# A change to a kernel

A Trainium2 kernel in raw Bass. Each change is traced through the code before it is run; then its result is given, and at the end why.

## The inputs

From the reference program:

~~~python
kernel_name = 'mk_xattn_ffn_d2_seqx_r2_e0c076'
~~~

The reference program's inputs, by name, type and shape:

~~~text
x: float32 [8, 512, 512]
ctx_1024: float32 [8, 77, 512]
mask_BxS2_ik0: int32 [8, 77]
L0_xattn_q_w: float32 [512, 512]
L0_xattn_q_b: float32 [512]
L0_xattn_k_w: float32 [512, 512]
L0_xattn_k_b: float32 [512]
L0_xattn_v_w: float32 [512, 512]
L0_xattn_v_b: float32 [512]
L0_ffn_packed_weight: int32 [65536]
L0_ffn_weight_scale: float32 [1]
L0_ffn_bias: float32 [512]
L1_xattn_Wq: float32 [512, 16, 64]
L1_xattn_bq: float32 [16, 64]
L1_xattn_Wk: float32 [512, 16, 64]
L1_xattn_bk: float32 [16, 64]
L1_xattn_Wv: float32 [512, 16, 64]
L1_xattn_bv: float32 [16, 64]
L1_xattn_Wo: float32 [16, 64, 512]
L1_xattn_bo: float32 [512]
L1_ffn_w_freq_real: float32 [512, 512]
L1_ffn_w_freq_imag: float32 [512, 512]
L1_ffn_bias: float32 [512]
~~~

## The kernel

This version passes the check below. Parts that the changes do not touch are left out, as marked.

~~~python
import numpy as np
import concourse.bass as bass
from concourse import mybir
from contextlib import ExitStack
F32 = mybir.dt.float32
F16 = mybir.dt.float16
BF16 = mybir.dt.bfloat16
I32 = mybir.dt.int32
ALU = mybir.AluOpType
ACT = mybir.ActivationFunctionType
AX = mybir.AxisListType
P = 128
B, S, D = 8, 512, 512
KEYS = 77
ROWS = B * KEYS
NT = S // P
ND = D // P
H0, H1 = 32, 64
D1 = 16 * H1
ND1 = D1 // P
# ... lines 21 to 24 left out
RC = (ROWS + P - 1) // P
# ... lines 26 to 52 left out
class Iteration:
    def __init__(self, i, present):
        self.i, self.present = i, present
        lag = {"W": -1, "X": 0, "Y": 1, "Z": 2}
        self.done = {s: (i - lag[s] if s in present else (0 if isinstance(i, int) and i < lag[s] else B)) for s in STAGES}
        self.order = [u for u in BANK_ORDER if u[0] in present]
        self.hi_order = [u for u in HI_ORDER if u[0] in present]
    def uses(self, listed):
        return [u for u in listed if u[0] in self.present]
    def total(self, per):
        out = 0
        for s in STAGES:
            if per.get(s):
                out = out + self.done[s] * per[s]
        return out
    def bank(self, *use):
        k = self.order.index(use)
        return k % 2, self.total(PER) + k
    def hi(self, *use):
        return self.total(PER_HI) + self.hi_order.index(use)
    def unit(self, stage, u):
        k = u + (8 if stage == "Y" and "X" in self.present else 0)
        return self.total({"X": 8, "Y": 8}) + k
def plan():
    return ([(-1, "W"), (0, "WX"), (1, "WXY")], (2, B - 1, "WXYZ"), [(B - 1, "XYZ"), (B, "YZ"), (B + 1, "Z")])
# ... lines 78 to 90 left out
def program(nc, x, ctxT, mask, wq0, bq0, wk0, bk0, wv0, bv0, packed, wscale, bf0,
            wq1, bq1, wk1, bk1, wv1, bv1, wo, bo, wf, bf1, dft, eye, out):
    scr_k0 = nc.dram_tensor("scr_k0", (P, B, 2 * ND * KEYS), F16, kind="Internal").ap()
    scr_k1 = nc.dram_tensor("scr_k1", (P, B, 2 * ND1 * KEYS), F16, kind="Internal").ap()
    scr_v0 = nc.dram_tensor("scr_v0", (RC * P, 4, 2 * G * H0), F16, kind="Internal").ap()
    scr_v1 = nc.dram_tensor("scr_v1", (RC * P, 4, 2 * G * H1), F16, kind="Internal").ap()
    keep = ExitStack()
    with keep:
# ... lines 99 to 102 left out
        k["wq1"] = sb(keep, "wq1_hl", [P, 2, ND, D1], F16)
        k["wo"] = sb(keep, "wo_hl", [P, 2, ND1, D], F16)
# ... lines 105 to 109 left out
        k["bq1"] = sb(keep, "bq1_s", [P, ND1], F32)
# ... lines 111 to 115 left out
        k["inv"] = sb(keep, "inv", [P, 16], F32)
        k["factor"] = sb(keep, "factor", [P, 8], F32)
# ... lines 118 to 120 left out
S_CTX, S_WK0, S_WV0, S_WK1A, S_WK1B, S_WV1A, S_WV1B, S_K0, S_V0, S_K1, S_V1, S_WF, S_WQ0, S_WQ1, S_WO, S_M = range(16)
F_E0, F_E1, F_PV0, F_OUT, F_WSC, F_A, F_KV = range(7)
class Chain:
    def __init__(self, dve, sem):
        self.dve, self.sem, self.count = dve, sem, Count()
    def __call__(self, ins):
        v = self.count.next()
        ins.then_inc(self.sem, 1)
        self.dve.wait_ge(self.sem, v)
def find_scale(dve, step, k, slot, allmax, allmax_ready, n):
    dve.wait_ge(allmax_ready, n + 1)
    a = allmax[:, slot:slot + 1]
    step(dve.tensor_scalar(a, a, 1e-30, 1e37, ALU.max, ALU.min))
    step(dve.tensor_scalar(a.bitcast(I32), a.bitcast(I32), 0x7F800000, None, ALU.bitwise_and))
# ... lines 135 to 142 stand in the diff
    return sum(p for _, p in SPLITS[:n]) + (SPLITS[n][1] if parts is None else parts)
def setup(nc, k, ctxT, wk0, bk0, wv0, bv0, wk1, bk1, wv1, bv1, scr_k0, scr_k1, scr_v0, scr_v1,
          mask, wq0, bq0, packed, wscale, bf0, wq1, bq1, wo, bo, wf, bf1, dft, eye):
    here = ExitStack()
    with here:
        def sb(name, shape, dt):
            return here.enter_context(nc.sbuf_tensor(name, shape, dt))
        def sem(name):
            return here.enter_context(nc.semaphore(name))
        stage = sb("a_stage", [P, 2, ND * ROWS], F32)
# ... lines 153 to 155 left out
        a_vf = sb("a_a_vf", [P, RC * D1], F32)
        wo_ks = sb("a_wo_ks", [P, ND1 * ROWS], F32)
        wq1_vs = sb("a_wq1_vs", [P, RC * D1], F32)
# ... lines 159 to 168 left out
        kf = dft_kf[:, 0:ND1 * ROWS].rearrange("p (m r) -> p m r", m=ND1)
        vf = a_vf[:, :]
        ks, vs = wo_ks[:, :].bitcast(F16), wq1_vs[:, :].bitcast(F16)
        kb0, kb1 = sb("a_kb0", [P, ND], F32), sb("a_kb1", [P, ND1], F32)
        vb0, vb1 = sb("a_vb0", [P, D], F32), sb("a_vb1", [P, D1], F32)
        absmax, allmax, parts = sb("a_absmax", [P, 16], F32), sb("a_allmax", [P, 16], F32), sb("a_parts", [P, 16, 3], F32)
        kfac = sb("a_kfactor", [P, 4], F32)
        kbank = here.enter_context(nc.psum_tensor("a_kbank", [P, 4, D], F32))
        vbank = here.enter_context(nc.psum_tensor("a_vbank", [P, 4, D], F32))
        loaded = [sem(f"a_loaded{i}") for i in range(2)]
        tern_in, small_in, dft_in, wq1_in, wo_in = sem("a_tern_in"), sem("a_small_in"), sem("a_dft_in"), sem("a_wq1_in"), sem("a_wo_in")
        dve_step, absmax_ready, allmax_ready = sem("a_dve_step"), sem("a_absmax_ready"), sem("a_allmax_ready")
        scale_ready, hi_done, lo_done = sem("a_scale_ready"), sem("a_hi_done"), sem("a_lo_done")
# ... lines 182 to 188 stand in the diff
                   ("WV1A", wv1[:, :, 0:D], ND * D)],
                  [("WF", wf[:, ND * D:2 * ND * D], ND * D), ("CTX", ctxT, ND * ROWS), ("WV0", wv0, ND * D),
                   ("WK1B", wk1[:, :, D:D1], ND * D), ("WV1B", wv1[:, :, D:D1], ND * D)]]
        W_PLACE = {"WK0": 0, "WV0": 1, "WK1A": 0, "WK1B": 1, "WV1A": 0, "WV1B": 1}
        PLACE_FREE = {"WK0": (f_full, F1), "WV0": (f_full, F1), "WK1A": (k_full, K0N), "WK1B": (v_full, RC),
                      "WV1A": (k_full, K0N + K1N // 2), "WV1B": (k_full, K0N + K1N)}
        SLOT = {"WF": S_WF, "WQ0": S_WQ0, "CTX": S_CTX, "WQ1": S_WQ1, "WO": S_WO, "WK0": S_WK0, "WV0": S_WV0, "M": S_M,
                "WK1A": S_WK1A, "WK1B": S_WK1B, "K0": S_K0, "WV1A": S_WV1A, "V0": S_V0, "WV1B": S_WV1B, "K1": S_K1, "V1": S_V1}
        def flat(t):
            return t.rearrange("p a n -> p (a n)")
        def pieces(name):
            if name == "WF":
                return [[(stage[:, i, 0:ND * D], flat(w_hl[:, i, 0, :, :]), flat(w_hl[:, i, 1, :, :]))] for i in range(2)]
            if name == "CTX":
                return [[(stage[:, 1, :], flat(ctx_hl[:, 0, :, :]), flat(ctx_hl[:, 1, :, :]))]]
            if name == "WQ0":
                return [[(stage[:, 0, 0:ND * D], flat(k["wq0"][:, 0, :, :]), flat(k["wq0"][:, 1, :, :]))]]
            if name == "M":
                return [[(flat(mf), flat(k["m"][:, 0, :, :]), flat(k["m"][:, 1, :, :]))]]
            if name in ("WQ1", "WO"):
                w, src = (k["wq1"], wq1_vs) if name == "WQ1" else (k["wo"], wo_ks)
# ... lines 210 to 215 left out
            if name in ("K0", "K1"):
                m, m0 = (ND, ND) if name == "K0" else (ND1, 0)
                o = ks[:, 0:B * 2 * m * KEYS].rearrange("p (b h m k) -> p h m b k", b=B, h=2, m=m)
                i = kf[:, m0:m0 + m, :].rearrange("p m (b k) -> p m b k", b=B)
                return [[(i[:, j], o[:, 0, j], o[:, 1, j]) for j in range(p * ND, (p + 1) * ND)] for p in range(m // ND)]
            n = D if name == "V0" else D1
            o = vs[:, 0:RC * 2 * n].rearrange("p (r j h d) -> p h (r j) d", r=RC, j=4, h=2)
            i = vf[:, 0:RC * n].rearrange("p (rj d) -> p rj d", d=n // 4)
            cuts = [(0, 4 * RC)] if name == "V0" else [(0, 2 * RC), (2 * RC, 4 * RC)]
# ... lines 225 to 227 left out
        def _(sp):
            def load(i, n):
                name, src, width = STAGED[i][n]
                if n:
                    sp.wait_ge(lo_done, split_count(STAGED[i][n - 1][0]))
                o = stage[:, i, 0:width]
# ... lines 234 to 244 left out
            sp.dma_start(k["factor"][:, F_WSC:F_WSC + 1], wscale.partition_broadcast(P)).then_inc(small_in, 16)
            sp.dma_start(kb0[:, :], bk0).then_inc(small_in, 16)
            sp.dma_start(kb1[:, :], bk1).then_inc(small_in, 16)
            sp.dma_start(vb0[:, :], bv0.partition_broadcast(P)).then_inc(small_in, 16)
            sp.dma_start(vb1[:, :], bv1.partition_broadcast(P)).then_inc(small_in, 16)
# ... lines 250 to 254 left out
            sp.dma_start(wq1_vs[:, 0:ND * D1], wq1).then_inc(wq1_in, 16)
            load(0, 2)
            sp.wait_ge(tern_full, ND)
            sp.dma_start(wo_ks[:, 0:ND1 * D], wo).then_inc(wo_in, 16)
# ... lines 259 to 262 left out
            sp.wait_ge(lo_done, split_count("K0"))
            sp.dma_start(scr_k0.rearrange("p b n -> p (b n)"), ks[:, 0:B * 2 * ND * KEYS]).then_inc(kout, 16)
            load(1, 4)
            sp.wait_ge(lo_done, split_count("V0"))
            sp.dma_start(scr_v0.rearrange("(r p) j n -> p r (j n)", p=P),
                         vs[:, 0:RC * 2 * D].rearrange("p (r n) -> p r n", r=RC)).then_inc(vout, 16)
            sp.wait_ge(lo_done, split_count("K1"))
            sp.dma_start(scr_k1.rearrange("p b n -> p (b n)"), ks).then_inc(kout, 16)
            sp.wait_ge(lo_done, split_count("V1"))
            sp.dma_start(scr_v1.rearrange("(r p) j n -> p r (j n)", p=P),
                         vs.rearrange("p (r n) -> p r n", r=RC)).then_inc(vout, 16)
            sp.wait_ge(kout, 32)
            sp.wait_ge(vout, 32)
        @block.gpsimd
        def _(pool):
            for n, (name, _) in enumerate(SPLITS):
                s = slice(SLOT[name], SLOT[name] + 1)
                pool.wait_ge(absmax_ready, n + 1)
                pool.partition_all_reduce(allmax[:, s], absmax[:, s], P, bass.bass_isa.ReduceOp.absmax).then_inc(allmax_ready, 1)
        @block.vector
        def _(dve):
            step = Chain(dve, dve_step)
            arrival = {name: (loaded[i], 16 * (n + 1)) for i in range(2) for n, (name, _, _) in enumerate(STAGED[i])}
            arrival["WQ1"], arrival["WO"] = (wq1_in, 16), (wo_in, 16)
            biased = {"WQ0": k["bq0"], "WQ1": k["bq1"]}
            def maximum(name, views=None):
                slot = SLOT[name]
                am = absmax[:, slot:slot + 1]
                if name in arrival:
                    dve.wait_ge(*arrival[name])
                views = views or [p[0][0] for p in pieces(name)]
                if len(views) == 1 and name not in biased:
                    dve.tensor_reduce(am, views[0], AX.X, ALU.max, apply_absolute_value=True).then_inc(absmax_ready, 1)
                    return
                for j, v in enumerate(views):
                    if name == "WF" and j == 0:
                        dve.wait_ge(loaded[0], 16)
                    if name == "WF" and j == 1:
                        dve.wait_ge(loaded[1], 16)
                    last = dve.tensor_reduce(parts[:, slot, j:j + 1], v, AX.X, ALU.max, apply_absolute_value=True)
                step(last)
                n = len(views)
                if name in biased:
                    b = biased[name]
                    step(dve.tensor_reduce(parts[:, slot, n:n + 1], b[:, :], AX.X, ALU.max, apply_absolute_value=True))
# ... lines 308 to 313 stand in the diff
                if name in biased:
# ... lines 315 to 323 stand in the diff
                                                       op0=ALU.mult, op1=ALU.subtract)
                    ins.then_inc(lo_done, 1)
            def split(name):
                maximum(name)
                scaling(name)
                low(name)
            def ternary():
                dve.wait_ge(tern_in, 32)
                for s in range(4):
# ... lines 333 to 339 left out
            def mask_rows():
                step(dve.tensor_scalar(mkf, mraw, 0.0, None, ALU.is_gt))
                step(dve.tensor_reduce(nval, mkf, AX.X, ALU.add))
                step(dve.tensor_scalar(nval, nval, -1.0, float(KEYS), ALU.mult, ALU.add))
                step(dve.reciprocal(nval, nval))
                step(dve.tensor_scalar(nval, nval, 0.0, None, ALU.mult))
                step(dve.tensor_scalar(mkf, mkf, BIG, None, ALU.mult))
                step(dve.tensor_tensor(k["maskall"][:, :, :], mkf,
                                       nval.rearrange("o (b u) -> o b u", u=1).broadcast_to([1, B, KEYS]), ALU.add))
            def fw_low(js):
                for j in js:
                    dve.wait_ge(f_hi, j + 1)
                    dve.scalar_tensor_tensor(out=a_hl[:, j // ND, 1, j % ND, :], in0=kbank[:, j % 4, :], scalar=0.25,
                                             in1=a_hl[:, j // ND, 0, j % ND, :], op0=ALU.mult, op1=ALU.subtract).then_inc(f_free, 1)
            def m_evacuate(js):
# ... lines 355 to 364 stand in the diff
                                             scalar=k["factor"][0:rows, F_KV:F_KV + 1], in1=bias[0:rows, :],
                                             op0=ALU.mult, op1=ALU.add).then_inc(v_free, 1)
            def factor(slot, a, b, c):
                f = k["factor"][:, slot:slot + 1]
                if b is None:
                    step(dve.tensor_scalar(f, k["inv"][:, a:a + 1], c, None, ALU.mult))
                else:
                    step(dve.tensor_scalar(f, k["inv"][:, a:a + 1], k["inv"][:, b:b + 1], None, ALU.mult))
                    step(dve.tensor_scalar(f, f, c, None, ALU.mult))
            split("WF")
            step(dve.tensor_scalar(k["factor"][:, F_A:F_A + 1], k["inv"][:, S_WF:S_WF + 1], 4.0 / D, None, ALU.mult))
            ternary()
            dve.wait_ge(small_in, 16 * 11)
            mask_rows()
            fw_low([0])
            ternary_columns()
            split("WQ0")
# ... lines 382 to 423 stand in the diff
            factor(F_E1, S_WQ1, S_K1, float(H1) ** -0.5)
            factor(F_PV0, S_V0, None, 1.0 / PS)
            factor(F_OUT, S_V1, S_WO, 1.0 / PS)
        @block.scalar
        def _(act):
            def high(name):
                slot = SLOT[name]
                act.wait_ge(scale_ready, NTH[name] + 1)
                if name in PLACE_FREE:
                    act.wait_ge(*PLACE_FREE[name])
                if name == "K1":
                    act.wait_ge(kout, 16)
                if name == "V1":
                    act.wait_ge(vout, 16)
                for part in pieces(name):
                    for src, hi, lo in part:
                        ins = act.activation(hi, src, ACT.Copy, scale=k["scale"][:, slot:slot + 1])
                    ins.then_inc(hi_done, 1)
            def fw_high(js):
                for j in js:
                    act.wait_ge(f_full, j + 1)
                    act.activation(a_hl[:, j // ND, 0, j % ND, :], kbank[:, j % 4, :], ACT.Copy, scale=0.25).then_inc(f_hi, 1)
            def k_factor(slot, j):
                act.activation(kfac[:, j:j + 1], k["inv"][:, S_CTX:S_CTX + 1], ACT.Copy,
                               scale=k["inv"][:, slot:slot + 1]).then_inc(kfac_ready, 1)
                act.wait_ge(kfac_ready, j + 1)
            def k_evacuate(n0, m0, bias, j, halves):
                for h in halves:
                    m, half, n = h // 2, h % 2, n0 + h
                    act.wait_ge(k_full, n + 1)
                    act.activation(kf[:, m0 + m, half * ROWS // 2:(half + 1) * ROWS // 2], kbank[:, n % 4, 0:ROWS // 2],
                                   ACT.Identity, bias=bias[:, m:m + 1], scale=kfac[:, j:j + 1]).then_inc(k_free, 1)
            high("WF")
            fw_high([0])
# ... lines 458 to 476 stand in the diff
            act.wait_ge(lo_done, split_count("K0"))
            k_evacuate(2 * K0N, ND, kb1[:, ND:ND1], 2, range(0, 4))
            high("V0")
            k_evacuate(2 * K0N, ND, kb1[:, ND:ND1], 2, range(4, 8))
            high("WV1B")
            high("K1")
            high("V1")
        @block.tensor
        def _(pe):
            def keys(name, n0):
                pe.wait_ge(lo_done, split_count(name))
                for m in range(ND):
                    for half in range(2):
                        n = n0 + 2 * m + half
                        if n >= 4:
                            pe.wait_ge(k_free, n - 3)
# ... lines 493 to 499 left out
            def values(name, n0):
                pe.wait_ge(lo_done, split_count(name))
                for r in range(RC):
                    rows, n = (P if r < RC - 1 else RL), n0 + r
                    if n >= 4:
                        pe.wait_ge(v_free, n - 3)
# ... lines 506 to 538 left out
            keys("WK0", 0)
            pe.wait_ge(tern_done, ND)
            values("WV0", 0)
            keys("WK1A", K0N)
            keys("WK1B", 2 * K0N)
            values("WV1A", RC)
            values("WV1B", 2 * RC)
def layers(nc, k, x, scr_k0, scr_k1, scr_v0, scr_v1, out):
    here = ExitStack()
    with here:
        def sb(name, shape, dt):
            return here.enter_context(nc.sbuf_tensor(name, shape, dt))
        def sem(name):
            return here.enter_context(nc.semaphore(name))
        x1 = sb("x1", [P, NT, D], F32)
        x2 = sb("x2", [P, NT, D], F32)
        x2b = sb("x2b", [P, NT, D], F32)
        x3 = sb("x3", [P, NT, D], F32)
        xn = sb("xn", [P, NT, D], F32)
        qi = sb("qi", [P, NT, D], BF16)
# ... lines 559 to 562 left out
        qc = sb("qc", [P, 2, ND1, S], F16)
        prT = sb("prT", [CH, 2, G, 3, S], F16)
        pr = [sb(f"pr{i}", [P, 2, GKP], F32) for i in range(4)]
        kd = sb("kd", [P, 2, ND1, KEYS], F16)
        k0d, k1d = kd[:, 0, :, :].rearrange("p (h m) n -> p h m n", h=2), kd[:, :, :, :]
        k0b = sb("k0b", [P, 2, ND, 4, KEYS], F16)
        k1b = sb("k1b", [P, 2, ND1, 2, KEYS], F16)
# ... lines 570 to 574 left out
        stats = sb("stats", [P, 4, NT, 6], F32)
        mean, half = sb("mean", [P, 4, NT], F32), sb("half", [P, 4, NT], F32)
        var, rstd = sb("var", [P, 4, NT], F32), sb("rstd", [P, 4, NT], F32)
        mhalf = sb("mhalf", [P, NT], F32)
        amax, ascale, cscale = sb("amax", [P, NT], F32), sb("ascale", [P, NT], F32), sb("cscale", [P, NT], F32)
# ... lines 580 to 582 left out
        dve_step, prep = sem("dve_step"), sem("prep")
        x_loaded, k0_loaded, k1_loaded, v0_loaded, v1_loaded, stored = (sem(n) for n in (
            "x_loaded", "k0_loaded", "k1_loaded", "v0_loaded", "v1_loaded", "stored"))
        k0_ready, k1_ready = sem("k0_ready"), sem("k1_ready")
        bank_full, bank_hi, bank_free = sem("bank_full"), sem("bank_hi"), sem("bank_free")
        scores_full, shifted, exp_done, sums_ready, probs_ready = (sem(n) for n in (
            "scores_full", "shifted", "exp_done", "sums_ready", "probs_ready"))
        prT_full, prT_hi, prT_free = sem("prT_full"), sem("prT_hi"), sem("prT_free")
        ln_var = [sem(f"ln_var{i}") for i in range(4)]
        ln_rstd = [sem(f"ln_rstd{i}") for i in range(4)]
        ln_done = [sem(f"ln_done{i}") for i in range(4)]
        x1_biased, x2_biased, x3_biased = sem("x1_biased"), sem("x2_biased"), sem("x3_biased")
        x_v = x.rearrange("b (p t) d -> b p t d", t=NT)
        out_v = out.rearrange("b (p t) d -> b p t d", t=NT)
# ... lines 597 to 605 left out
        def unit_place(stage, u):
            return (u // 2, u % 2) if stage == "X" else (u % NT, u // NT)
        def parts(j, b, tiles):
            return (2 * b + (2 if tiles.stop == NT else 1)) if j == 1 else b + 1
# ... lines 610 to 612 left out
        def _(sp):
            def load_k(layer, b):
                scr_k, kl, width = (scr_k0, k0_loaded, 2 * ND * KEYS) if layer == 0 else (scr_k1, k1_loaded, 2 * ND1 * KEYS)
                sp.dma_start(kd[:, :, :, :].rearrange("p h m n -> p (h m n)")[:, 0:width], scr_k[:, b, :]).then_inc(kl, 16)
            def load_v(layer, b):
                for hh, c, r0, k0, n in PIECES:
                    if layer == 0:
                        src = scr_v0[bass.ds(b * KEYS + k0, n), hh, :]
                        sp.dma_start(v0b[r0:r0 + n, c, hh - c, :, :, :].rearrange("p h g d -> p (h g d)"), src).then_inc(v0_loaded, 16)
                    else:
# ... lines 623 to 628 stand in the diff
                if "Y" in it.present:
                    sp.wait_ge(k0_ready, it.done["X"] + 1 if "X" in it.present else B)
                    load_k(1, it.done["Y"])
# ... lines 632 to 648 stand in the diff
                    sp.dma_start(out_v[it.done["Z"]], x3[:, :, :]).then_inc(stored, 16)
            walk(sp, body)
            sp.wait_ge(stored, 16 * B)
        @block.gpsimd
# ... lines 653 to 659 stand in the diff
                last = pool.memset(pr[n][:, :, GK:GKP], 0.0)
            last.then_inc(prep, 1)
            pool.wait_ge(prep, PREP)
            def rstd_of(j, b, tiles=slice(0, NT)):
                pool.wait_ge(ln_var[j], parts(j, b, tiles))
                pool.tensor_tensor(rstd[:, j, tiles], var[:, j, tiles], mhalf[:, tiles], ALU.pow).then_inc(ln_rstd[j], 1)
            def normalise(U, n):
                p = pr[n % 4]
                pool.wait_ge(sums_ready, U + 1)
                v = p[:, :, 0:GK].rearrange("p g (h n) -> p g h n", h=4)
                s = sm[:, n % 4, :].rearrange("p (g h u) -> p g h u", g=2, u=1).broadcast_to([P, 2, 4, KEYS])
                pool.tensor_tensor(v, v, s, ALU.mult).then_inc(probs_ready, 1)
            def add_bias(o, a, bias, ready, normed, b, t):
                if normed is not None:
                    pool.wait_ge(normed, NT * b + t + 1)
                pool.tensor_tensor(o[:, t, :], a[:, t, :], bias[:, :], ALU.add).then_inc(ready, 1)
            def body(it, loop):
                X, Y, Z, Wb = (it.done[s] for s in "XYZW")
                pres = it.present
# ... lines 679 to 685 left out
                for t in range(NT):
                    if t == 2 and "X" in pres:
                        for tile in (0, 1):
                            add_bias(x1, x1, k["bf0"], x1_biased, ln_done[1], X, tile)
                        rstd_of(1, X, slice(2, NT))
                    if "Y" in pres:
                        if t == 0 and "Z" in pres:
                            pool.wait_ge(bank_free, it.bank("Z", "out", NT - 1)[1] + 1)
                        add_bias(x2b, x2, k["bo"], x2_biased, None, Y, t)
                for u in range(8):
                    if "X" in pres and u == 4:
                        rstd_of(2, X)
                    if u == 6 and "W" in pres:
# ... lines 699 to 701 left out
                    if "X" in pres and u == 0:
                        for tile in (2, 3):
                            add_bias(x1, x1, k["bf0"], x1_biased, ln_done[1], X, tile)
                    if "Z" in pres and 1 <= u <= NT:
# ... lines 706 to 708 left out
        def _(act):
            act.wait_ge(prep, PREP)
            def hi_part(it, use, o, **kw):
                bank, n = it.bank(*use)
                act.wait_ge(bank_full, n + 1)
# ... lines 714 to 719 left out
            def exp(it, stage, u):
# ... lines 721 to 723 left out
                act.activation(pr[u % 4][:, :, 0:GK], pr[u % 4][:, :, 0:GK], ACT.Exp,
                               scale=k["factor"][:, f:f + 1]).then_inc(exp_done, 1)
# ... lines 726 to 731 left out
            def diagonal(layer, it, b):
                kd, kb, n, w = (k0d, k0b, 4, H0) if layer == 0 else (k1d, k1b, 2, H1)
# ... lines 734 to 740 left out
            def body(it, loop):
                X, Y, Z, Wb = (it.done[s] for s in "XYZW")
                pres = it.present
                def high(use):
                    stage, what, n = use
                    if what == "t" and stage != "X":
                        transposed(it, stage, n, xT4 if stage == "Z" else xT)
                    elif what == "q":
                        q, bias = (qc, k["bq1"]) if stage == "Y" else (q0T, k["bq0"])
                        hi_part(it, use, q[:, 0, n, :], func=ACT.Identity, bias=bias[:, n:n + 1])
                    elif use[:2] == ("Y", "pv"):
                        hi_part(it, use, qc[:, 0, n, :], func=ACT.Copy)
                def softmax(stage, listed, s):
# ... lines 754 to 757 left out
                    for use in it.uses(listed[s]):
                        high(use)
# ... lines 760 to 763 left out
                for use in it.uses(M_USES):
                    high(use)
                for s in range(10):
                    softmax("Y", B_USES, s)
                    if s == 5 and "W" in pres:
                        diagonal(0, it, Wb)
                for use in it.uses(C_USES):
                    high(use)
            walk(act, body)
# ... lines 773 to 778 stand in the diff
                for t in tiles:
                    last = dve.bn_stats(stats[:, j, t, :], src[:, t, :])
                if tiles[-1] == NT - 1 or (j == 1 and tiles[-1] == 1):
                    step(last)
                    ts = slice(0, NT) if j != 1 else slice(tiles[-1] - 1, tiles[-1] + 1)
                    m, v, h = mean[:, j, ts], var[:, j, ts], half[:, j, ts]
                    e, o = stats[:, j, ts, 1], stats[:, j, ts, 4]
                    dve.tensor_tensor(m, e, o, ALU.add)
                    dve.tensor_tensor(h, e, o, ALU.subtract)
                    step(dve.tensor_tensor(v, stats[:, j, ts, 2], stats[:, j, ts, 5], ALU.add))
                    dve.tensor_scalar(m, m, 0.5, None, ALU.mult)
                    dve.tensor_scalar(v, v, 1.0 / D, EPS, ALU.mult, ALU.add)
                    step(dve.scalar_tensor_tensor(out=h, in0=h, scalar=0.25, in1=h, op0=ALU.mult, op1=ALU.mult))
                    dve.tensor_tensor(v, v, h, ALU.add).then_inc(ln_var[j], 1)
            def ln_apply(j, src, tiles, b, signal=True):
                if tiles[0] == 0 or (j == 1 and tiles[0] == 2):
                    dve.wait_ge(ln_rstd[j], parts(j, b, slice(0, tiles[-1] + 1)))
                for t in tiles:
                    ins = dve.tensor_scalar(xn[:, t, :], src[:, t, :], mean[:, j, t:t + 1], rstd[:, j, t:t + 1],
                                            ALU.subtract, ALU.mult)
# ... lines 799 to 801 left out
            def quantise_a(t, b):
                pair = slice(t, t + 2)
                step(ln_apply(1, x1, [t, t + 1], b, signal=False))
                step(dve.tensor_reduce(amax[:, pair], xn[:, pair, :], AX.X, ALU.max, apply_absolute_value=True))
            def quantise_b(t):
                pair = slice(t, t + 2)
                step(dve.tensor_scalar(amax[:, pair], amax[:, pair], 1e-5, None, ALU.max))
                dve.tensor_scalar(cscale[:, pair], amax[:, pair], k["factor"][:, F_WSC:F_WSC + 1], None, ALU.mult)
                step(dve.reciprocal(ascale[:, pair], amax[:, pair]))
                step(dve.tensor_scalar(ascale[:, pair], ascale[:, pair], 127.0, None, ALU.mult))
                for j in (t, t + 1):
                    ins = dve.tensor_scalar(xn[:, j, :], xn[:, j, :], ascale[:, j:j + 1], MAGIC, ALU.mult, ALU.add)
                step(ins)
                dve.tensor_scalar(qi[:, pair, :], xn[:, pair, :], MAGIC, 127.0, ALU.subtract, ALU.min).then_inc(ln_done[1], 2)
            def lo_part(it, use, lo, hi, bias=0.0):
# ... lines 817 to 821 left out
                if isinstance(bias, float):
                    ins = dve.tensor_tensor(lo, src, hi, ALU.subtract)
                else:
                    ins = dve.scalar_tensor_tensor(out=lo, in0=src, scalar=bias, in1=hi, op0=ALU.add, op1=ALU.subtract)
                ins.then_inc(bank_free, 1)
            def add_to(it, use, o, factor, a):
                bank, n = it.bank(*use)
                dve.wait_ge(bank_full, n + 1)
                dve.scalar_tensor_tensor(out=o, in0=wb[:, bank, :], scalar=factor, in1=a,
                                         op0=ALU.mult, op1=ALU.add).then_inc(bank_free, 1)
# ... lines 832 to 836 left out
            def maxima(it, stage, u):
# ... lines 838 to 841 left out
                step(dve.tensor_reduce(m, s, AX.X, ALU.max))
                m = mx[:, u % 4, :].rearrange("p (g h u) -> p g h u", g=2, u=1).broadcast_to([P, 2, 4, KEYS])
                dve.tensor_tensor(four(pr[u % 4][:, :, 0:GK]), s, m, ALU.subtract).then_inc(shifted, 1)
            def sums(it, stage, u):
                U = it.unit(stage, u)
                dve.wait_ge(exp_done, U + 1)
                step(dve.tensor_reduce(sm[:, u % 4, :].rearrange("p (g h) -> p g h", g=2), four(pr[u % 4][:, :, 0:GK]), AX.X, ALU.add))
                dve.reciprocal(sm[:, u % 4, :], sm[:, u % 4, :]).then_inc(sums_ready, 1)
            def prT_low(it, stage, u):
# ... lines 851 to 853 left out
                for g in range(2):
                    ins = dve.scalar_tensor_tensor(out=pair[1][:, 3 * g:3 * g + 3], in0=ptb[0:CH, g, 0:3 * P].rearrange("p (c n) -> p c n", c=3),
                                                   scalar=PS, in1=pair[0][:, 3 * g:3 * g + 3], op0=ALU.mult, op1=ALU.subtract)
                ins.then_inc(prT_free, 1)
            f = k["factor"]
            def values0_done(it, t):
                add_to(it, ("X", "pv", t), x1[:, t, :], f[:, F_PV0:F_PV0 + 1], x1[:, t, :])
                dve.wait_ge(bank_free, it.bank("X", "pv", t)[1] + 1)
                ln_stats(1, x1, [t])
            def body(it, loop):
# ... lines 864 to 868 left out
                def low(use):
                    stage, what, n = use
                    if use[:2] == ("X", "t"):
                        bank, before = it.bank(*use)
                        dve.wait_ge(bank_full, before + 1)
                        dve.tensor_copy(qiT[:, :, n * P:(n + 1) * P], wb[:, bank, :].bitcast(BF16)[:, 0:D].rearrange(
                            "p (c n) -> p c n", c=ND)).then_inc(bank_free, 1)
                    elif what == "t":
                        transposed(it, stage, n, xT4 if stage == "Z" else xT)
                    elif what == "q":
                        q, bias = (qc, k["bq1"]) if stage == "Y" else (q0T, k["bq0"])
                        lo_part(it, use, q[:, 1, n, :], q[:, 0, n, :], bias[:, n:n + 1])
                    elif use[:2] == ("X", "pv"):
                        values0_done(it, n)
                    elif use[:2] == ("Y", "pv"):
                        lo_part(it, use, qc[:, 1, n, :], qc[:, 0, n, :])
                    elif what == "out":
                        if n == 0 and not (isinstance(Z, int) and Z == 0):
                            dve.wait_ge(stored, 16 * Z)
                        dve.wait_ge(x2_biased, NT * Z + n + 1)
                        add_to(it, use, x3[:, n, :], f[:, F_OUT:F_OUT + 1], x2b[:, n, :])
                    elif use[:2] == ("X", "f"):
                        dve.wait_ge(x1_biased, NT * X + n + 1)
                        if "Y" in pres:
                            dve.wait_ge(x2_biased, NT * Y + n + 1)
                        add_to(it, use, x2[:, n, :], cscale[:, n:n + 1], x1[:, n, :])
                    else:
                        dve.wait_ge(x3_biased, NT * Z + n + 1)
                        add_to(it, use, x3[:, n, :], k["inv"][:, S_M:S_M + 1], x3[:, n, :])
# ... lines 898 to 905 left out
                for s in range(10):
                    softmax("X", s)
                    if "Z" in pres and s in (3, 5, 7, 8):
                        t = (s - 2) // 2
                        dve.wait_ge(bank_free, it.bank("Z", "out", t)[1] + 1)
# ... lines 911 to 924 left out
                for s in range(10):
                    softmax("Y", s)
                    if "W" in pres and s == 7:
                        if "X" in pres:
                            dve.wait_ge(ln_done[1], NT * (X + 1))
# ... lines 930 to 932 left out
                    if "Z" in pres and s in (0, 1):
                        if "X" in pres:
                            dve.wait_ge(ln_done[1], NT * (X + 1))
                        ln_apply(3, x3, [2 * s, 2 * s + 1], Z)
                    if "X" in pres and s in (3, 4):
                        dve.wait_ge(bank_free, it.bank("X", "f", 2 * s - 5)[1] + 1)
                        ln_stats(2, x2, [2 * s - 6, 2 * s - 5])
                    if "W" in pres:
                        if s == 5:
                            dve.wait_ge(x_loaded, 16 * (Wb + 1))
# ... lines 943 to 954 left out
        def _(pe):
            pe.wait_ge(prep, PREP)
            ident, identb = k["ident"], k["identb"]
            def take(it, *use):
                bank, n = it.bank(*use)
                if not (isinstance(n, int) and n < 2):
                    pe.wait_ge(bank_free, n - 1)
                return bank
            def transpose_tile(it, stage, t):
                j = "WXYZ".index(stage)
                bank = take(it, stage, "t", t)
                pe.wait_ge(ln_done[j], NT * it.done[stage] + t + 1)
# ... lines 967 to 971 left out
                ins.then_inc(bank_full, 1)
            def project(it, stage, m, w, src):
                bank = take(it, stage, "q", m)
                if m == 0:
                    pe.wait_ge(bank_free, it.bank(stage, "t", NT - 1)[1] + 1)
# ... lines 977 to 979 left out
                ins.then_inc(bank_full, 1)
# ... lines 981 to 1007 left out
            def values0(it, t):
# ... lines 1009 to 1017 left out
                ins.then_inc(bank_full, 1)
            def values1(it, pair):
# ... lines 1020 to 1026 left out
                ins.then_inc(bank_full, 1)
            def output(it, t):
                bank = take(it, "Z", "out", t)
                if t == 0:
                    pe.wait_ge(bank_free, it.bank(*it.order[0])[1])
# ... lines 1032 to 1034 left out
                ins.then_inc(bank_full, 1)
            def ffn0(it, t):
                bank = take(it, "X", "f", t)
                pe.wait_ge(bank_free, it.bank("X", "t", t)[1] + 1)
                for c in range(ND):
                    ins = pe.matmul(wb[:, bank, :], qiT[:, c, t * P:(t + 1) * P], k["tern"][:, c, :], start=c == 0, stop=c == ND - 1)
                ins.then_inc(bank_full, 1)
            def ffn1(it, t):
                bank = take(it, "Z", "f", t)
                pe.wait_ge(bank_free, it.bank("Z", "t", t)[1] + 1)
# ... lines 1045 to 1047 left out
                ins.then_inc(bank_full, 1)
            def body(it, loop):
# ... lines 1050 to 1063 left out
                def softmax(stage, listed, s):
                    if stage in pres:
                        if s + 1 < 8:
                            if stage == "Y" and s + 1 == NT:
                                pe.wait_ge(bank_free, it.bank("Y", "q", ND1 - 1)[1] + 1)
# ... lines 1069 to 1073 left out
                if "X" in pres:
                    pe.wait_ge(k0_ready, X + 1)
                    later = 0 if isinstance(it.i, int) and it.i < 2 else AFTER_W
                    pe.wait_ge(bank_free, it.bank(*it.order[0])[1] - later)
# ... lines 1078 to 1084 left out
                if "Y" in pres:
                    pe.wait_ge(k1_ready, Y + 1)
                    pe.wait_ge(bank_free, it.bank("Y", "q", 3)[1] + 1)
# ... lines 1088 to 1096 left out
def constants():
# ... lines 1098 to 1100 left out
    parts = []
# ... lines 1102 to 1106 left out
    return np.ascontiguousarray(np.concatenate(parts, axis=1)), np.eye(P, dtype=np.float32)
# ... lines 1108 to 1155 left out
~~~

## The check

Each version is built for the chip and then run in the instruction-level simulator with its race detector on. The run must end, and the outputs must be finite and agree with the reference within bounds. A version can fail by a data race, a semaphore race, a deadlock, NaN or inf, wrong values, a read of memory that it has not written, or a refusal by the build. The simulator fills memory that was never written with NaN and refuses most reads of bytes that still belong to an earlier tile.

## Change 1, to the kernel above

~~~diff
--- before.py
+++ after.py
@@ -135,8 +135,8 @@
     step(dve.reciprocal(k["scale"][:, slot:slot + 1], a))
     step(dve.tensor_scalar(k["scale"][:, slot:slot + 1], k["scale"][:, slot:slot + 1], 32.0, None, ALU.mult))
     step(dve.tensor_scalar(k["inv"][:, slot:slot + 1], a, 1.0 / 32.0, None, ALU.mult))
-SPLITS = [("WF", 2), ("WQ0", 1), ("CTX", 1), ("WQ1", 2), ("WO", 2), ("WK0", 1), ("WV0", 1), ("M", 1), ("WK1A", 1), ("WK1B", 1),
-          ("K0", 1), ("WV1A", 1), ("V0", 1), ("WV1B", 1), ("K1", 2), ("V1", 2)]
+SPLITS = [("WF", 2), ("WQ0", 1), ("CTX", 1), ("WQ1", 2), ("WK0", 1), ("WO", 2), ("M", 1), ("WV0", 1), ("WK1A", 1), ("K0", 1),
+          ("WK1B", 1), ("WV1A", 1), ("V0", 1), ("WV1B", 1), ("K1", 2), ("V1", 2)]
 NTH = {name: n for n, (name, _) in enumerate(SPLITS)}
 def split_count(name, parts=None):
     n = NTH[name]
@@ -182,7 +182,7 @@
         k_full, k_free, v_full, v_free = sem("a_k_full"), sem("a_k_free"), sem("a_v_full"), sem("a_v_free")
         f_full, f_hi, f_free = sem("a_f_full"), sem("a_f_hi"), sem("a_f_free")
         tern_rows, tern_full, tern_done = sem("a_tern_rows"), sem("a_tern_full"), sem("a_tern_done")
-        kout, vout, kfac_ready = sem("a_kout"), sem("a_vout"), sem("a_kfac_ready")
+        kout, vout, kfac_ready, part_max = sem("a_kout"), sem("a_vout"), sem("a_kfac_ready"), sem("a_part_max")
         K0N, K1N = 2 * ND, 2 * ND1
         F1, F2 = 2 * ND, 3 * ND
         STAGED = [[("WF", wf[:, 0:ND * D], ND * D), ("WQ0", wq0, ND * D), ("WK0", wk0, ND * D), ("WK1A", wk1[:, :, 0:D], ND * D),
@@ -308,6 +308,13 @@
                     step(dve.tensor_scalar(parts[:, slot, n:n + 1], parts[:, slot, n:n + 1], 1.0 / 256.0, None, ALU.mult))
                     n += 1
                 dve.tensor_reduce(am, parts[:, slot, 0:n], AX.X, ALU.max).then_inc(absmax_ready, 1)
+            def part_maximum(name, j, view):
+                slot = SLOT[name]
+                dve.tensor_reduce(parts[:, slot, j:j + 1], view, AX.X, ALU.max, apply_absolute_value=True).then_inc(part_max, 1)
+            def joined_maximum(name, n, done):
+                slot = SLOT[name]
+                dve.wait_ge(part_max, done)
+                dve.tensor_reduce(absmax[:, slot:slot + 1], parts[:, slot, 0:n], AX.X, ALU.max).then_inc(absmax_ready, 1)
             def scaling(name):
                 slot = SLOT[name]
                 find_scale(dve, step, k, slot, allmax, allmax_ready, NTH[name])
@@ -315,9 +322,11 @@
                     b = biased[name]
                     step(dve.tensor_scalar(b[:, :], b[:, :], k["scale"][:, slot:slot + 1], None, ALU.mult))
                 dve.tensor_copy(allmax[:, slot:slot + 1], k["scale"][:, slot:slot + 1]).then_inc(scale_ready, 1)
-            def low(name):
+            def low(name, only=None):
                 slot = SLOT[name]
                 for p, part in enumerate(pieces(name)):
+                    if only is not None and p != only:
+                        continue
                     dve.wait_ge(hi_done, split_count(name, p + 1))
                     for src, hi, lo in part:
                         ins = dve.scalar_tensor_tensor(out=lo, in0=src, scalar=k["scale"][:, slot:slot + 1], in1=hi,
@@ -355,10 +364,11 @@
                 for j in js:
                     dve.wait_ge(f_full, F1 + j + 1)
                     dve.tensor_scalar(mf[:, j, :], kbank[:, j % 4, :], k["factor"][:, F_A:F_A + 1], None, ALU.mult).then_inc(f_free, 1)
-            def v_evacuate(slot, bias, n0, col, width):
-                step(dve.tensor_tensor(k["factor"][:, F_KV:F_KV + 1], k["inv"][:, S_CTX:S_CTX + 1],
-                                       k["inv"][:, slot:slot + 1], ALU.mult))
-                for r in range(RC):
+            def v_evacuate(slot, bias, n0, col, width, chunks=range(RC)):
+                if chunks[0] == 0:
+                    step(dve.tensor_tensor(k["factor"][:, F_KV:F_KV + 1], k["inv"][:, S_CTX:S_CTX + 1],
+                                           k["inv"][:, slot:slot + 1], ALU.mult))
+                for r in chunks:
                     rows = P if r < RC - 1 else RL
                     dve.wait_ge(v_full, n0 + r + 1)
                     dve.scalar_tensor_tensor(out=vf[0:rows, r * width + col:r * width + col + D], in0=vbank[0:rows, (n0 + r) % 4, :],
@@ -382,42 +392,55 @@
             fw_low([1, 2])
             split("CTX")
             fw_low([3, 4])
-            split("WQ1")
-            fw_low([5, 6, 7])
+            maximum("WQ1")
+            fw_low([5])
+            scaling("WQ1")
+            low("WQ1")
+            fw_low([6, 7])
+            split("WK0")
             split("WO")
-            split("WK0")
-            m_evacuate([0, 1, 2])
-            split("WV0")
-            m_evacuate([3])
+            m_evacuate([0, 1, 2, 3])
             dve.wait_ge(f_free, F2)
             split("M")
+            split("WV0")
             f = k["factor"][:, F_WSC:F_WSC + 1]
             step(dve.tensor_scalar(f, f, 1.0 / 127.0, None, ALU.mult))
             split("WK1A")
             dve.wait_ge(k_full, 1)
             dve.memset(vf[96:P, (RC - 1) * D:RC * D], 0.0)
             step(dve.memset(vf[96:P, (RC - 1) * D1:RC * D1], 0.0))
-            v_evacuate(S_WV0, vb0, 0, 0, D)
-            split("WK1B")
+            v_evacuate(S_WV0, vb0, 0, 0, D, range(3))
             dve.wait_ge(k_free, K0N)
             maximum("K0", [kf[:, ND:2 * ND, :].rearrange("p m r -> p (m r)")])
             scaling("K0")
             low("K0")
+            v_evacuate(S_WV0, vb0, 0, 0, D, range(3, RC))
+            split("WK1B")
             split("WV1A")
             dve.wait_ge(v_free, RC)
             maximum("V0", [vf[:, 0:RC * D]])
             scaling("V0")
             low("V0")
+            dve.wait_ge(k_free, K0N + K1N // 2)
+            part_maximum("K1", 0, kf[:, 0:ND, :].rearrange("p m r -> p (m r)"))
             split("WV1B")
             dve.wait_ge(lo_done, split_count("V0"))
             v_evacuate(S_WV1A, vb1[:, 0:D], RC, 0, D1)
             dve.wait_ge(k_free, K0N + K1N)
-            maximum("K1", [kf[:, :, :].rearrange("p m r -> p (m r)")])
+            part_maximum("K1", 1, kf[:, ND:ND1, :].rearrange("p m r -> p (m r)"))
+            joined_maximum("K1", 2, 2)
+            dve.wait_ge(v_free, 2 * RC)
+            v1 = vf.rearrange("p (r n) -> p r n", r=RC)
             scaling("K1")
-            v_evacuate(S_WV1B, vb1[:, D:D1], 2 * RC, D, D1)
-            low("K1")
+            v_evacuate(S_WV1B, vb1[:, D:D1], 2 * RC, D, D1, range(2))
+            low("K1", 0)
+            v_evacuate(S_WV1B, vb1[:, D:D1], 2 * RC, D, D1, range(2, 4))
+            low("K1", 1)
+            part_maximum("V1", 0, v1[:, 0:4, :].rearrange("p r n -> p (r n)"))
+            v_evacuate(S_WV1B, vb1[:, D:D1], 2 * RC, D, D1, range(4, RC))
             dve.wait_ge(v_free, 3 * RC)
-            maximum("V1", [vf])
+            part_maximum("V1", 1, v1[:, 4, :])
+            joined_maximum("V1", 2, 4)
             scaling("V1")
             low("V1")
             factor(F_E0, S_WQ0, S_K0, float(H0) ** -0.5)
@@ -458,19 +481,21 @@
             high("WQ0")
             fw_high([1, 2])
             high("CTX")
-            fw_high([3, 4])
+            fw_high([3, 4, 5])
             high("WQ1")
-            fw_high([5, 6, 7])
-            for name in ("WO", "WK0", "WV0", "M"):
+            fw_high([6, 7])
+            for name in ("WK0", "WO", "M"):
                 high(name)
             act.wait_ge(small_in, 16 * 11)
             k_factor(S_WK0, 0)
-            k_evacuate(0, ND, kb0[:, :], 0, range(8))
+            k_evacuate(0, ND, kb0[:, :], 0, range(0, 4))
+            high("WV0")
+            k_evacuate(0, ND, kb0[:, :], 0, range(4, 8))
             high("WK1A")
+            k_factor(S_WK1A, 1)
+            high("K0")
+            k_evacuate(K0N, 0, kb1[:, 0:ND], 1, range(0, 4))
             high("WK1B")
-            k_factor(S_WK1A, 1)
-            k_evacuate(K0N, 0, kb1[:, 0:ND], 1, range(0, 4))
-            high("K0")
             k_evacuate(K0N, 0, kb1[:, 0:ND], 1, range(4, 8))
             high("WV1A")
             k_factor(S_WK1B, 2)
@@ -623,6 +648,8 @@
                         src = scr_v1[bass.ds(b * KEYS + k0, n), hh, :]
                         sp.dma_start(v1b[r0:r0 + n, :, :, V1SLOT[hh, c], :].rearrange("p h g d -> p (h g) d"),
                                      src.rearrange("p (q d) -> p q d", d=H1)).then_inc(v1_loaded, 16)
+            sp.dma_start(x1[:, :, :], x_v[0]).then_inc(x_loaded, 16)
+            load_k(0, 0)
             sp.wait_ge(prep, PREP)
             def body(it, loop):
                 i = it.i
@@ -632,17 +659,17 @@
                     if not (isinstance(i, int) and i == 1):
                         sp.wait_ge(bank_full, it.bank(*it.order[0])[1])
                     load_v(1, it.done["Y"])
-                if "W" in it.present:
+                if it.present == "W":
+                    load_v(0, 0)
+                elif "W" in it.present:
                     if "Y" in it.present:
                         sp.wait_ge(k1_ready, it.done["Y"] + 1)
-                    elif "X" in it.present:
+                    else:
                         sp.wait_ge(k0_ready, it.done["X"] + 1)
                     load_k(0, it.done["W"])
-                    if "X" in it.present:
-                        sp.wait_ge(bank_full, it.bank("X", "pv", NT - 1)[1] + 1)
+                    sp.wait_ge(bank_full, it.bank("X", "pv", NT - 1)[1] + 1)
                     load_v(0, it.done["W"])
-                    if "X" in it.present:
-                        sp.wait_ge(bank_free, it.bank("X", "f", NT - 1)[1] + 1)
+                    sp.wait_ge(bank_free, it.bank("X", "f", NT - 1)[1] + 1)
                     sp.dma_start(x1[:, :, :], x_v[it.done["W"]]).then_inc(x_loaded, 16)
                 if "Z" in it.present:
                     sp.wait_ge(bank_free, it.bank("Z", "f", NT - 1)[1] + 1)
@@ -653,7 +680,6 @@
         def _(pool):
             pool.memset(v0b[:, :, :, :, :, :], 0.0).then_inc(prep, 1)
             pool.memset(v1b[:, :, :, :, :], 0.0).then_inc(prep, 1)
-            pool.memset(k0b[:, :, :, :, :], 0.0).then_inc(prep, 1)
             pool.memset(ones[:, :], 1.0).then_inc(prep, 1)
             pool.memset(mhalf[:, :], -0.5).then_inc(prep, 1)
             for n in range(4):
@@ -773,6 +799,7 @@
         @block.vector
         def _(dve):
             step = Chain(dve, dve_step)
+            dve.memset(k0b[:, :, :, :, :], 0.0).then_inc(prep, 1)
             dve.memset(k1b[:, :, :, :, :], 0.0).then_inc(prep, 1)
             dve.wait_ge(prep, PREP)
             def ln_stats(j, src, tiles):
~~~

### Trace

1. The diff, in order.
- `SPLITS` is reordered: WF, WQ0, CTX, WQ1, WK0, WO, M, WV0, WK1A, K0, WK1B, WV1A, V0, WV1B, K1, V1. This feeds `NTH`, `split_count` and the pool loop.
- A new semaphore `part_max` is added.
- New helpers `part_maximum` (writes a `parts` column) and `joined_maximum` (reduces the columns into `absmax`).
- `low` gains `only`, one piece at a time.
- `v_evacuate` gains `chunks`; `F_KV` is computed only when `chunks[0] == 0`.
- The DVE setup sequence is reordered; the K1 and V1 maxima are cut in two, and `low("K1")` and the WV1B evacuation are interleaved.
- The ACT sequence is reordered to match.
- In `layers`, sp issues `x1` and `load_k(0, 0)` before the `prep` wait; the W branch is rewritten.
- The `k0b` memset moves from pool to DVE.

2. Does the order of maxima on DVE match the pool loop, which waits `absmax_ready, n + 1`? DVE runs WF, WQ0, CTX, WQ1, WK0, WO, M, WV0, WK1A, K0, WK1B, WV1A, V0, WV1B, K1 (joined), V1 (joined). That is `SPLITS` exactly. ACT's `high` order is the same list. Counts: the parts before K1 sum to 17, K1 ends at 19 and V1 at 21. `low("K1", 0)` waits `hi_done` 18 and `low("K1", 1)` waits 19, as ACT emits them.

3. Deadlock around WQ1. DVE signals the WQ1 maximum, then `fw_low([5])` waits `f_hi` 6. ACT runs `fw_high([3, 4, 5])` before `high("WQ1")`, so 6 arrives. `low("WQ1")` then gets its hi parts, and 6, 7 follow on both engines. WK0's `PLACE_FREE` is `f_full` 8, reached once products 6 and 7 are made.

4. M and the first keys. `split("WK0")` now ends before `m_evacuate([0, 1, 2, 3])`, while `keys("WK0", 0)`, which writes `kbank`, waits for WK0's lo count. Before the change `split("WK0")` also preceded every `m_evacuate`, so this relation is unchanged. The PE lines between are left out, and no finding rests on them.

5. WV0 and WK1A. ACT evacuates keys 0 to 3 (k_free 4), runs `high("WV0")`, then evacuates 4 to 7. PE keys n=7 needs k_free 4, so k_full reaches 8 and `high("WK1A")` passes its place wait. DVE reaches WV0 and WK1A in that order. With RC = 5, values r=4 needs v_free 1, which `range(3)` supplies before K0.

6. K0 moved ahead of WK1B. DVE waits `k_free` 8, then ACT's `high("K0")` comes directly after `k_factor(S_WK1A, 1)`. The following `k_evacuate(K0N, 0, ...)` writes `kf[:, 0:4]`, while K0 reads `kf[:, 4:8]`, so the regions are disjoint. The later write to `kf[:, 4:8]` sits behind `act.wait_ge(lo_done, split_count("K0"))`. `high("WK1B")` waits v_full 5, obtained in step 5.

7. `F_KV` across split evacuations. For WV0, `range(3, RC)` reuses the value set by `range(3)`; no instruction between them writes it. For WV1B the rewrite follows `dve.wait_ge(v_free, 2 * RC)`, so WV1A's evacuations have finished reading it.

8. K1 halves. Part 0 reads `kf[:, 0:ND]` after `k_free` 16, when WK1A's eight evacuations are complete; ACT is by then writing only the upper half. Part 1 follows `k_free` 24. `joined_maximum("K1", 2, 2)` waits `part_max` 2 before reading both columns. These are ordered.

9. V1 part 0: which wait orders its read behind its writers? The reader is `part_maximum("V1", 0, v1[:, 0:4, :]...)`, covering chunks 0 to 3, all 1024 columns. WV1A's half (columns 0 to 511 of each chunk) is covered by `dve.wait_ge(v_free, 2 * RC)`, value 10. WV1B's half (columns 512 to 1023) is written by `v_evacuate(..., range(2))` and `range(2, 4)`, which raise `v_free` to 11, 12, 13, 14.

10. DVE waits after those writes and before the read:
- in `range(2, 4)`: `v_full` 13 and 14;
- in `low("K1", 0)` and `low("K1", 1)`: `hi_done` 18 and 19.

No wait for `v_free` 14 stands there; the next is `dve.wait_ge(v_free, 3 * RC)`, after the read. No `step` intervenes either, because `chunks[0]` is 2 for that call.

11. Could one of those waits imply completion indirectly? ACT's K1 pieces read `kf` and wait on `scale_ready` and `kout`, none of which depends on WV1B's evacuation. PE's value n=13 waits `v_free` n-3 = 10, so `v_full` 14 implies only 10 evacuations. Not even chunk 0's write (11) is covered.

12. Does DVE queue order suffice? The Trainium skill's Vector-engine page says a same-engine read-after-write is not made safe by the DRAIN: a reader directly behind its writer was measured reading stale data without a semaphore. It also says one intervening DVE op removed the staleness in those measurements. Here `low("K1", 1)` places four instructions between the chunk 3 write and the read, so the value would probably be right. The check, however, includes a race detector, and ordering is what it judges. The kernel itself waits on DVE's own counts for this pattern: `m_evacuate` then `f_free, F2`; WV0's evacuation then `v_free, RC`; `values0_done` then `bank_free`; `Chain` everywhere else. The read of chunks 0 to 3 is unordered.

13. The V1 tail. Part 1 reads `v1[:, 4, :]` after `v_free` 15, and `joined_maximum("V1", 2, 4)` waits `part_max` 4. Rows 104 to 127 of chunk 4 hold the memset zeros, so there is no NaN.

14. `layers`. The `prep` contributions stay equal in number: one leaves pool, one enters DVE. The early loads write `x1` and `kd`, which none of the printed prep memsets touch. In the W-only trip only `load_v(0, 0)` remains, after the `prep` wait, so the `v0b` zeroing comes first. Later W trips (WX, WXY, WXYZ) all contain X, so dropping the X tests changes nothing.

15. Weighing: orders and counts agree, and no wait cycle appears in the printed lines. The one fault is in step 10: the V1 part 0 reduction reads `vf` chunks whose WV1B writes on the same engine no semaphore orders. It lies on the straight-line path, on every schedule. The forecast is a data race reported on `a_a_vf`; the remaining chance is that the detector accepts in-order DVE execution with operations between.

Verdict before the run: it fails with a data race (chance of passing: 12 in 100).

### Result

The version failed with a data race.

~~~text
RaceCondition: Single-core race (core 0)
READ(a_a_vf) without proper synchronization with prior op WRITE(a_a_vf) which is DVE instruction #187, but this READ is only synchronized with DVE instructions through #186.
Prior Instruction I-505 : DVE TensorScalarPtr wait:S[a_v_full]>=11 out=[dt.float32@a_a_vf_set+512:[[5120, 128], [1, 512]]] in=[dt.float32@a_vbank_set+1024:[[2048, 128], [1, 512]], dt.float32@factor_set+6:[[8, 128], [1, 1]], dt.float32@a_vb1_set+512:[[1024, 128], [1, 512]]] op0=AluOpType.mult reverse0=False op1=AluOpType.add reverse1=False apply_transpose=False is_tensor_scalar_addr=False is_scalar_tensor_tensor=True is_tensor_tensor_scan=False negate_second_output=False  update:S[a_v_free]++1
Current Instruction I-522 : DVE TensorReduce out=[dt.float32@a_parts_set+30:[[48, 128], [1, 1]]] in=[dt.float32@a_a_vf_set:[[5120, 128], [1, 4096]]] op=AluOpType.max axis=AxisListType.X apply_absolute_value=True  update:S[a_part_max]++1
~~~

## Trying a fix

Steps 9 to 11 found this: I-505 waits `a_v_full` 11, so it is WV1B's chunk 0 write, raising `v_free` to 11; I-522 is V1's part 0, reading 4096 columns. The message names only chunk 0; count 14 covers all four chunks.

~~~diff
--- before.py
+++ after.py
@@ -437,4 +437,5 @@
             v_evacuate(S_WV1B, vb1[:, D:D1], 2 * RC, D, D1, range(2, 4))
             low("K1", 1)
+            dve.wait_ge(v_free, 2 * RC + 4)
             part_maximum("V1", 0, v1[:, 0:4, :].rearrange("p r n -> p (r n)"))
             v_evacuate(S_WV1B, vb1[:, D:D1], 2 * RC, D, D1, range(4, RC))
~~~

`v_free` reaches 14 only through ten earlier evacuations and the four WV1B ones already issued, so the wait orders every write of chunks 0 to 3 before the read and cannot block on anything later. Chunk 4's increment is issued after it. K1's halves and V1's last chunk already have their waits. The remaining risk is a second fault hidden so far, in the reordered setup against left-out lines or in the early loads of `layers`. Chance of passing: 88 in 100.

The patched version passed the check.

The run confirms that with the wait for 14 the read passes, and that no second fault stands behind the first in the check; the patched version was not run on a chip. The patch cures the fault and keeps the whole change. The Vector engine can no longer start the part reduction before chunk 3's write completes, which the read needs anyway. The same wait just above `low("K1", 1)` would also serve.

## Why change 1 failed

The rule, from the message and the Trainium skill's Vector-engine page: a same-engine read after a write on the Vector engine needs a wait or an explicit drain between them. In the kernel before the change, `dve.wait_ge(v_free, 3 * RC)` stood before `maximum("V1", [vf])` and protected these lines. The page measured no staleness with one intervening DVE op; at least four intervene here, so a chip would likely read right. That was not run.

The trace in hindsight. The forecast was right, and steps 9 to 11 decided it. One clause is too broad: step 12's "`Chain` everywhere else" overlooks other waits on DVE's own counts, such as the `bank_free` wait before `ln_stats(2, x2, ...)` and the `part_max` wait in `joined_maximum`; nothing rests on it. Step 15's doubt, whether the detector accepts DVE queue order with operations between, is settled by the message: it does not. Step 4 left PE's unprinted lines open; the patched version keeps that order and passes.

To carry over. When a whole-buffer reduction is cut into parts and moved among its writers on one engine, check that a semaphore wait or an explicit drain between the last writer and each partial read covers the writes of every chunk that the part reads. A wait on another engine's counter supplies this only where that engine had waited for those writes, directly or through other engines, and a skipped `step` does not supply it.
